# A change to a kernel

A Trainium2 kernel in raw Bass. Each change is traced through the code before it is run; then its result is given, and at the end why.

## The inputs

From the reference program:

~~~python
kernel_name = 'mk_flamingo_gated_d4_seqx_r4_c07a69'
~~~

The reference program's inputs, by name, type and shape:

~~~text
x: float32 [32, 112, 256]
ctx_1024: float32 [32, 375, 256]
mask_BxS2_bk0: bool [32, 375]
mask_BxSxS2_fk0: float32 [32, 112, 375]
mask_BxS2_bf1: bool [32, 375]
mask_BxSxS2_ik1: int32 [32, 112, 375]
g_xattn: float32 [4]
g_ffn: float32 [4]
L0_xattn_Wq: float32 [256, 256]
L0_xattn_bq: float32 [256]
L0_xattn_Wk: float32 [256, 256]
L0_xattn_bk: float32 [256]
L0_xattn_Wo: float32 [256, 256]
L0_xattn_bo: float32 [256]
L0_ffn_Wr: float32 [256, 8]
L0_ffn_norm_w: float32 [8, 256]
L0_ffn_Wg: float32 [8, 256, 512]
L0_ffn_Wu: float32 [8, 256, 512]
L0_ffn_Wd: float32 [8, 512, 256]
L0_ffn_f_norm: float32 [256]
L0_ffn_fWg: float32 [256, 128]
L0_ffn_fWu: float32 [256, 128]
L0_ffn_fWd: float32 [128, 256]
L1_ffn_ew: float32 [6, 3]
L1_ffn_act_w: float32 [6]
L1_ffn_We: float32 [20, 256, 256]
L1_ffn_be: float32 [20, 256]
L1_ffn_Wq: float32 [6, 256, 256]
L1_ffn_Wk: float32 [6, 256, 256]
L1_ffn_Wv: float32 [6, 256, 256]
L1_ffn_Wo: float32 [6, 256, 256]
L1_ffn_ln_g: float32 [256]
L1_ffn_ln_b: float32 [256]
L2_xattn_Wq: float32 [256, 256]
L2_xattn_bq: float32 [256]
L2_xattn_Wk: float32 [256, 256]
L2_xattn_bk: float32 [256]
L2_xattn_Wv: float32 [256, 256]
L2_xattn_bv: float32 [256]
L2_xattn_Wo: float32 [256, 256]
L2_xattn_bo: float32 [256]
L2_ffn_ternary_weight: int32 [256, 256]
L2_ffn_bias: float32 [256]
L2_ffn_act_scale: float32 []
L3_xattn_gamma: float32 [256]
L3_xattn_beta: float32 [256]
L3_ffn_router_w: float32 [8, 256]
L3_ffn_router_b: float32 [8]
L3_ffn_expert_weights: float32 [8, 256, 256]
~~~

## The kernel

This version passes the check below. Parts that the changes do not touch are left out, as marked.

~~~python
import concourse.bass as bass
from concourse import mybir
from itertools import count as counter
F32 = mybir.dt.float32
U32 = mybir.dt.uint32
I32 = mybir.dt.int32
U8 = mybir.dt.uint8
ALU = mybir.AluOpType
ACT = mybir.ActivationFunctionType
AX = mybir.AxisListType
B, S, D, L = 32, 112, 256, 375
P = 128
DC = D // P
KC = 3
KR = L // KC
NB = 8
ITERS = B // NB
BODY = 2 * NB
LN_EPS = 1e-5
# ... lines 20 to 23 left out
def sem(nc, name):
    return nc.alloc_semaphore(f"{name}_{next(SERIAL)}")
def sb(nc, name, shape, dtype):
    return nc.alloc_sbuf_tensor(f"{name}_{next(SERIAL)}", shape, dtype)
def batch(t, b):
    return t[:, bass.ds(b, 1), :].rearrange("p a d -> p (a d)")
def pipeline(count, stages):
    for t in range(count + max(lag for _, lag in stages)):
        for stage, lag in stages:
            if 0 <= t - lag < count:
                stage(t - lag)
# ... lines 35 to 41 left out
        def _(sp):
            sp.wait_ge(k.stored, 16 * (B // 2))
# ... lines 44 to 130 left out
def first_attention(k):
    nc = k.nc
    CT, XR, AHEAD, LAG = 4, 4, 10, 3
    with nc.cleanup_on_exit():
# ... lines 135 to 145 left out
        stats = sb(nc, "stats", [S, B, 6], F32)
        mean_var = sb(nc, "mean_var", [S, B, 2], F32)
        var_eps = sb(nc, "var_eps", [S, B], F32)
        rstd = sb(nc, "rstd", [S, B], F32)
        xn = sb(nc, "xn", [S, XR, D], F32)
        xn_t = sb(nc, "xn_t", [P, 2, DC, S], F32)
# ... lines 152 to 154 left out
        add = sb(nc, "add", [S, 2, L], F32)
        probs = sb(nc, "probs", [S, LAG, L], F32)
        neg_top = sb(nc, "neg_top", [S, LAG], F32)
        row_sum = sb(nc, "row_sum", [S, B], F32)
        gain = sb(nc, "gain", [S, B], F32)
# ... lines 160 to 163 left out
        GROUP = 4
# ... lines 165 to 189 left out
                    pool.tensor_scalar(var_eps[:, cut], mean_var[:, cut, 1], LN_EPS, None, ALU.add).then_inc(s["eps_added"], 1)
                    pool.wait_ge(s["eps_added"], g + 1)
                    pool.tensor_tensor(rstd[:, cut], var_eps[:, cut], k.neg_half[0:S, 0:GROUP], ALU.pow).then_inc(s["rstd_done"], 1)
# ... lines 193 to 229 left out
                def norm(j):
                    dve.wait_ge(s["rstd_done"], j // GROUP + 1)
                    dve.wait_ge(s["mean_done"], j + 1)
                    if j >= XR:
                        dve.wait_ge(s["xn_transposed"], j - XR + 1)
                    dve.tensor_scalar(xn[:, j % XR, :], batch(k.x_sb, j), mean_var[:, j, 0:1], rstd[:, j:j + 1], ALU.subtract, ALU.mult).then_inc(s["normed"], 1)
# ... lines 236 to 403 left out
def masked_attention(k, layer):
    nc = k.nc
    SCALE = D ** -0.5
    CT, MR, LAG, XR, AHEAD = 4, 4, 3, 4, 10
    mask_dram = k.inputs["mask_BxSxS2_fk0"] if layer == 1 else k.inputs["mask_BxSxS2_ik1"]
    with nc.cleanup_on_exit():
        mask_in = sb(nc, "mask_in", [S, MR, L], F32 if layer == 1 else I32)
        ctx_t = sb(nc, "ctx_t", [P, CT, DC, L], F32)
        stats = sb(nc, "stats", [S, B, 6], F32)
        mean_var = sb(nc, "mean_var", [S, B, 2], F32)
        var_eps = sb(nc, "var_eps", [S, B], F32)
        rstd = sb(nc, "rstd", [S, B], F32)
        xn = sb(nc, "xn", [S, XR, D], F32)
        xn_t = sb(nc, "xn_t", [P, 2, DC, S], F32)
        keep = sb(nc, "keep", [S, 2, L], F32)
        add = sb(nc, "add", [S, 2, L], F32)
        kept = sb(nc, "kept", [S, 2, L], F32)
        probs = sb(nc, "probs", [S, LAG, L], F32)
# ... lines 422 to 424 left out
        gain = sb(nc, "gain", [S, B], F32)
# ... lines 426 to 433 left out
        GROUP = 4
# ... lines 435 to 441 left out
        with nc.Block() as block:
# ... lines 443 to 467 left out
            def _(pool):
                def norm_scale(g):
                    cut = slice(g * GROUP, (g + 1) * GROUP)
                    pool.wait_ge(s["mean_done"], (g + 1) * GROUP)
                    pool.tensor_scalar(var_eps[:, cut], mean_var[:, cut, 1], LN_EPS, None, ALU.add).then_inc(s["eps_added"], 1)
                    pool.wait_ge(s["eps_added"], g + 1)
                    pool.tensor_tensor(rstd[:, cut], var_eps[:, cut], k.neg_half[0:S, 0:GROUP], ALU.pow).then_inc(s["rstd_done"], 1)
# ... lines 475 to 486 left out
                def out_scale(j):
                    cut = slice(j, j + 1)
# ... lines 489 to 506 left out
            def _(dve):
                def statistics(j):
                    dve.bn_stats(stats[:, j, :], batch(k.x_sb, j)).then_inc(s["stats_done"], 1)
                    dve.wait_ge(s["stats_done"], j + 1)
                    dve.bn_aggr(mean_var[:, j, :], stats[:, j, :]).then_inc(s["mean_done"], 1)
                def norm(j):
                    dve.wait_ge(s["rstd_done"], j // GROUP + 1)
                    dve.wait_ge(s["mean_done"], j + 1)
                    if j >= XR:
                        dve.wait_ge(s["xn_transposed"], j - XR + 1)
                    dve.tensor_scalar(xn[:, j % XR, :], batch(k.x_sb, j), mean_var[:, j, 0:1], rstd[:, j:j + 1], ALU.subtract, ALU.mult).then_inc(s["normed"], 1)
# ... lines 518 to 530 left out
                def row_gain(j):
                    cut = slice(j, j + 1)
# ... lines 533 to 591 left out
            def _(act):
                def copy_xn(j):
# ... lines 594 to 597 left out
                    act.activation(xn_t[:, u, :, :], k.ps[:, XNT + u, 0:DC * S].rearrange("p (c q) -> p c q", c=DC), ACT.Copy,
                                   scale=-SCALE).then_inc(s["xn_t_copied"], 1)
# ... lines 600 to 671 left out
GH = 2
# ... lines 673 to 688 left out
            def _(sp):
                for e in range(E):
                    sp.dma_start(w.wg[:, e, :, :], k.inputs["L0_ffn_Wg"][e].rearrange("(c p) f -> p c f", p=P)).then_inc(w.expert_loaded[e], 16)
                    sp.dma_start(w.wu[:, e, :, :], k.inputs["L0_ffn_Wu"][e].rearrange("(c p) f -> p c f", p=P)).then_inc(w.expert_loaded[e], 16)
                    sp.dma_start(w.wd[:, e, :, :], k.inputs["L0_ffn_Wd"][e].rearrange("(c p) d -> p c d", p=P)).then_inc(w.expert_loaded[e], 16)
# ... lines 694 to 706 left out
            def _(dve):
                dve.memset(w.counts[:, :], 0.0)
                dve.wait_ge(iota_ready, 2)
                dve.tensor_copy(w.iota[:, :], iota_i[:, :])
                dve.tensor_copy(w.base[:, :], base_i[:, :])
                dve.wait_ge(shared_loaded, 80)
                for c in range(DC):
                    dve.tensor_scalar(w.fwg[:, c, :], w.fwg[:, c, :], f_norm[:, c:c + 1], None, ALU.mult)
            @block.gpsimd
            def _(pool):
                pool.iota(iota_i[:, :], pattern=[[1, E]], base=0, channel_multiplier=0).then_inc(iota_ready, 1)
                pool.iota(base_i[:, :], pattern=[[CAPACITY, E]], base=0, channel_multiplier=0).then_inc(iota_ready, 1)
                pool.wait_ge(k.queue_zeroed, k.zero_dmas * 16)
def route_tokens(k, w):
    nc = k.nc
    with nc.cleanup_on_exit():
        stats = sb(nc, "stats", [S, G, 6], F32)
        mean_var = sb(nc, "mean_var", [S, G, 2], F32)
        var_eps = sb(nc, "var_eps", [S, G], F32)
        rstd = sb(nc, "rstd", [S, G], F32)
# ... lines 727 to 731 left out
        logits = sb(nc, "logits", [S, G, E], F32)
        top = sb(nc, "top", [S, G], F32)
        exps = sb(nc, "exps", [S, G, E], F32)
        total = sb(nc, "total", [S, G], F32)
        probs = sb(nc, "probs", [S, G, E], F32)
        best = sb(nc, "best", [S, G, 8], F32)
        best_at = sb(nc, "best_at", [S, G, 8], U32)
        best_f = sb(nc, "best_f", [S, G, 8], F32)
        route = sb(nc, "route", [S, TOP_K, G, E], F32)
        routes = sb(nc, "routes", [S, G, E], F32)
        before = sb(nc, "before", [S, G + 1, E], F32)
# ... lines 743 to 757 left out
        XT, SMALL, GATE, UP, DOWN = 0, 4, 0, 2, 4
# ... lines 759 to 768 left out
                def _(dve):
                    dve.memset(last_xr[:, :, :], 0.0)
                    dve.memset(put_f[:, :, :], DROPPED).then_inc(filled, 1)
                    dve.wait_ge(filled, 1)
                    dve.tensor_copy(put_at[:, :, :], put_f[:, :, :])
        with nc.Fori(0, B // G) as it, nc.cleanup_on_exit():
# ... lines 775 to 777 left out
            first = it * G
            with nc.Block() as block:
                @block.gpsimd
                def _(pool):
                    step = [0]
                    def link(ins):
                        step[0] += 1
                        ins.then_inc(s["scale_step"], 1)
                        pool.wait_ge(s["scale_step"], step[0])
                    half, neg_half = k.half[0:S, 0:G], k.neg_half[0:S, 0:G]
# ... lines 788 to 796 left out
                def _(dve):
                    step = [0]
                    def link(ins):
                        step[0] += 1
                        ins.then_inc(s["dve_step"], 1)
                        dve.wait_ge(s["dve_step"], step[0])
                    def each(col, width):
                        return col.unsqueeze(2).broadcast_to([S, G, width])
# ... lines 805 to 815 left out
                    dve.tensor_copy(xr_t[:, 0, :].rearrange("p (h t) -> p h t", h=GH), k.ps[:, XT:XT + GH, 0:HS]).then_inc(s["xt_copied"], 1)
# ... lines 817 to 822 left out
                    dve.sem_inc(s["exps_ready"], 1)
# ... lines 824 to 857 left out
                    tg = k.tg[0:S, 4:5]
# ... lines 859 to 897 left out
                def _(pe):
                    for j in range(G):
                        pe.wait_ge(s["normed"], j + 1)
                        h, at = divmod(j, G // GH)
# ... lines 902 to 929 left out
                def _(pool):
                    scatter(pool, scattered)
def run_experts(k, w):
# ... lines 933 to 935 left out
    with nc.cleanup_on_exit():
# ... lines 937 to 945 left out
        RT, GATE, UP, DOWN = 0, 2, 4, 6
# ... lines 947 to 1039 left out
def add_outputs(k, w):
    nc = k.nc
    with nc.cleanup_on_exit():
# ... lines 1043 to 1045 left out
        with nc.Fori(0, B // G) as it, nc.cleanup_on_exit():
            s = {n: sem(nc, n) for n in ("fetch_ready", "coef_ready", "added")}
            in_sb = [sem(nc, f"rows{j}_in_sb") for j in range(G)]
            first = it * G
# ... lines 1050 to 1061 left out
                            dve.scalar_tensor_tensor(x, fetched[:, r, j, :], coef[:, r, j:j + 1], x, ALU.mult, ALU.add).then_inc(s["added"], 1)
                @block.gpsimd
                def _(pool):
                    pool.wait_ge(s["fetch_ready"], 1)
                    for j in range(G):
                        for r in range(TOP_K):
                            pool.indirect_dma_start(fetched[:, r, j, :], None, k.outputs[:, :],
                                                    bass.IndirectOffsetOnAxis(ap=fetch[:, r, j:j + 1], axis=0)).then_inc(in_sb[j], 16)
# ... lines 1070 to 1076 left out
        w.norm = sb(nc, "norm", [P, E, DC], F32)
# ... lines 1078 to 1081 left out
        w.iota = sb(nc, "iota", [S, E], F32)
# ... lines 1083 to 1095 left out
PS = PAIR * S
STREAMS = NB // PAIR
HQ = HEADS // 4
NLN_EPS = 1e-6
def searched_edges():
    first = 0
# ... lines 1102 to 1108 left out
def searched_weights(k, w):
    nc = k.nc
    edges = searched_edges()
    RING = NODES - 1
    with nc.cleanup_on_exit():
# ... lines 1114 to 1129 left out
        we = sb(nc, "we", [P, RING, 3, DC, D], F32)
# ... lines 1131 to 1228 left out
def searched_network(k):
    nc = k.nc
    edges = searched_edges()
    with nc.cleanup_on_exit():
# ... lines 1233 to 1238 left out
        stats = sb(nc, "stats", [S, NB, 6], F32)
        mean_var = sb(nc, "mean_var", [S, NB, 2], F32)
        var_eps = sb(nc, "var_eps", [S, NB], F32)
        rstd = sb(nc, "rstd", [S, NB], F32)
# ... lines 1243 to 1250 left out
        xn = sb(nc, "xn", [S, PAIR, D], F32)
# ... lines 1252 to 1257 left out
        top = sb(nc, "top", [S, 4, PAIR * HQ], F32)
        probs = sb(nc, "probs", [S, 2, 4, PAIR * HQ, S], F32)
# ... lines 1260 to 1287 left out
        with nc.Block() as block:
# ... lines 1289 to 1323 left out
                pool.tensor_scalar(var_eps[:, :], mean_var[:, :, 1], LN_EPS, None, ALU.add).then_inc(s["eps_added"], 1)
                pool.wait_ge(s["eps_added"], 1)
                pool.tensor_tensor(rstd[:, :], var_eps[:, :], k.neg_half[0:S, 0:NB], ALU.pow).then_inc(s["rstd_done"], 1)
# ... lines 1327 to 1462 left out
            def _(pe):
# ... lines 1464 to 1518 left out
                def project_out(m):
# ... lines 1520 to 1525 left out
                    for a in range(DC):
                        cut = slice(a * P, (a + 1) * P)
# ... lines 1528 to 1547 left out
                def attend(m):
# ... lines 1549 to 1555 left out
                    for b in range(PAIR):
                        pe.wait_ge(s["probs_t_copied"], PAIR * m + b + 1)
                        for h in range(HEADS):
                            rows = slice(h % 4 * HD, (h % 4 + 1) * HD)
                            at = h // 4 * PS + b * S
# ... lines 1561 to 1588 left out
UNIT = 4
# ... lines 1590 to 1592 left out
def many_headed_weights(k, w):
    nc = k.nc
    with nc.cleanup_on_exit():
# ... lines 1596 to 1598 left out
        cut = sem(nc, "cut")
        step = sem(nc, "step")
# ... lines 1601 to 1609 left out
            def _(sp):
                for t, src in zip(raw, (k.inputs["L2_xattn_Wq"], k.inputs["L2_xattn_Wk"], k.inputs["L2_xattn_Wv"], k.inputs["L2_xattn_Wo"])):
                    sp.dma_start(t[:, :, :], src.rearrange("(c p) d -> p c d", p=P)).then_inc(loaded, 16)
                for j in range(2):
                    sp.dma_start(w.ctx_t[:, j, :, :], k.ctx_t_dram[j].rearrange("(c p) l -> p c l", p=P)).then_inc(w.ctx_t_loaded[j], 16)
                sp.dma_start(w.pad[:, :], k.inputs["mask_BxS2_bf1"].rearrange("(a b) k -> a (b k)", a=1).partition_broadcast(S)).then_inc(w.pad_loaded, 16)
            @block.scalar
            def _(act):
                act.dma_start(w.bq[:, :], column(k.inputs["L2_xattn_bq"])).then_inc(columns_loaded, 16)
                act.dma_start(w.bk[:, :], column(k.inputs["L2_xattn_bk"])).then_inc(columns_loaded, 16)
                act.dma_start(bv[:, :], column(k.inputs["L2_xattn_bv"])).then_inc(columns_loaded, 16)
                act.dma_start(w.gbo[:, :], row(k.inputs["L2_xattn_bo"]).partition_broadcast(S)).then_inc(columns_loaded, 16)
# ... lines 1622 to 1633 left out
                def link(ins):
                    n[0] += 1
                    ins.then_inc(step, 1)
                    dve.wait_ge(step, n[0])
# ... lines 1638 to 1662 left out
def many_headed_attention(k):
    nc = k.nc
    with nc.cleanup_on_exit():
# ... lines 1666 to 1677 left out
        stats = sb(nc, "stats", [S, 2, 6], F32)
        mean_var = sb(nc, "mean_var", [S, 2, 2], F32)
        var_eps = sb(nc, "var_eps", [S, 2], F32)
        rstd = sb(nc, "rstd", [S, 2], F32)
        xn = sb(nc, "xn", [S, 2, D], F32)
        xn_t = sb(nc, "xn_t", [P, DC, S], F32)
# ... lines 1684 to 1686 left out
        add = sb(nc, "add", [S, 2, L], F32)
        probs = sb(nc, "probs", [S, 3, UNIT, L], F32)
# ... lines 1689 to 1694 left out
        SCORE, PT, ATT, SMALL = 0, 4, 6, 7
# ... lines 1696 to 1701 left out
        with nc.Block() as block:
            @block.sync
            def _(sp):
                for j in range(2, B):
                    sp.wait_ge(s["v2_done"], j - 1)
                    sp.dma_start(w.ctx_t[:, j % 2, :, :], k.ctx_t_dram[j].rearrange("(c p) l -> p c l", p=P)).then_inc(w.ctx_t_loaded[j % 2], 16)
# ... lines 1708 to 1714 left out
                    pool.tensor_scalar(var_eps[:, u:u + 1], mean_var[:, u, 1:2], LN_EPS, None, ALU.add).then_inc(s["eps_added"], 1)
                    pool.wait_ge(s["eps_added"], j + 1)
                    pool.tensor_tensor(rstd[:, u:u + 1], var_eps[:, u:u + 1], k.neg_half[0:S, 0:1], ALU.pow).then_inc(s["rstd_done"], 1)
# ... lines 1718 to 1720 left out
                    pool.tensor_scalar(xn[:, u, :], x, mean_var[:, u, 0:1], rstd[:, u:u + 1], ALU.subtract, ALU.mult).then_inc(s["normed"], 1)
# ... lines 1722 to 1728 left out
            def _(dve):
                def statistics(j):
                    if j >= 2:
                        dve.wait_ge(s["normed"], j - 1)
                    dve.bn_stats(stats[:, j % 2, :], batch(k.x_sb, j)).then_inc(s["stats_done"], 1)
                    dve.wait_ge(s["stats_done"], j + 1)
                    dve.bn_aggr(mean_var[:, j % 2, :], stats[:, j % 2, :]).then_inc(s["mean_done"], 1)
# ... lines 1736 to 1741 left out
                def mask_scores(n):
# ... lines 1743 to 1747 left out
                    for h in range(UNIT):
                        dve.tensor_tensor_reduce(out=probs[:, u, h, :], in0=k.ps[0:S, SCORE + h, 0:L], in1=add[:, j % 2, :], scale=1.0, scalar=BIG,
                                                 op0=ALU.add, op1=ALU.min, accum_out=neg_top[:, u, h:h + 1]).then_inc(s["logits_done"], 1)
# ... lines 1751 to 1755 left out
                def norm_att(j):
                    raw = k.ps[0:S, SMALL, :].rearrange("p (h e) -> p h e", h=H2)
                    dve.wait_ge(s["raw_transposed"], j + 1)
                    dve.reciprocal(inv_sum[:, :], raw[:, :, HD2]).then_inc(s["inv_done"], 1)
# ... lines 1760 to 1770 left out
                def residual(j):
# ... lines 1772 to 1774 left out
                    dve.scalar_tensor_tensor(x, k.ps[0:S, SMALL, 0:D], k.tg[0:S, 2:3], x, ALU.mult, ALU.add).then_inc(s["residual_done"], 1)
# ... lines 1776 to 1791 left out
            def _(act):
                def exp(n, half):
                    u = n % 3
                    for h in range(2 * half, 2 * half + 2):
                        act.wait_ge(s["logits_done"], UNIT * n + h + 1)
                        act.activation(probs[:, u, h, :], probs[:, u, h, :], ACT.Exp, bias=neg_top[:, u, h:h + 1], scale=-1.0).then_inc(s["probs_done"], 1)
# ... lines 1798 to 1803 left out
                def copy_xn(j):
                    act.wait_ge(s["xn_transposed"], j + 1)
                    act.activation(xn_t[:, :, :], k.ps[:, SMALL, D:D + DC * S].rearrange("p (a t) -> p a t", a=DC), ACT.Copy).then_inc(s["xn_t_copied"], 1)
# ... lines 1807 to 1848 left out
            def _(pe):
                def scores(n):
# ... lines 1851 to 1854 left out
                    if n:
                        pe.wait_ge(s["logits_done"], UNIT * n)
# ... lines 1857 to 1898 left out
                def transpose_xn(j):
                    pe.wait_ge(s["normed"], j + 1)
# ... lines 1901 to 1973 left out
def ternary_layer(k):
    nc = k.nc
    with nc.cleanup_on_exit():
        w_t = sb(nc, "w_t", [P, DC, D], F32)
        gbias = sb(nc, "gbias", [S, D], F32)
        scale = sb(nc, "scale", [S, 1], F32)
        inv_scale = sb(nc, "inv_scale", [S, 1], F32)
        with nc.cleanup_on_exit():
# ... lines 1982 to 1988 left out
            with nc.Block() as block:
                @block.sync
                def _(sp):
                    sp.dma_start(ternary_i[:, :, :], k.inputs["L2_ffn_ternary_weight"].rearrange("(c p) d -> p c d", p=P)).then_inc(loaded, 16)
                    sp.dma_start(gbias[:, :], row(k.inputs["L2_ffn_bias"]).partition_broadcast(S)).then_inc(rows_loaded, 16)
                    sp.dma_start(scale[:, :], row(k.inputs["L2_ffn_act_scale"]).partition_broadcast(S)).then_inc(rows_loaded, 16)
                @block.vector
                def _(dve):
# ... lines 1997 to 1999 left out
                    dve.tensor_scalar(gbias[:, :], gbias[:, :], k.tg[0:S, 6:7], None, ALU.mult)
                    dve.tensor_scalar(scale[:, :], scale[:, :], 1e-5, None, ALU.max).then_inc(scale_cut, 1)
                    dve.wait_ge(scale_cut, 1)
                    dve.reciprocal(inv_scale[:, :], scale[:, :])
# ... lines 2004 to 2006 left out
                def _(pe):
                    pe.wait_ge(shifted, 1)
                    for a in range(DC):
                        for c in range(DC):
                            mm = pe.transpose(k.ps[:, 0, a * D + c * P:a * D + (c + 1) * P], ternary[:, c, a * P:(a + 1) * P], k.ident[:, :])
                    mm.then_inc(transposed, 1)
        stats = sb(nc, "stats", [S, BODY, 6], F32)
        mean_var = sb(nc, "mean_var", [S, BODY, 2], F32)
        var_eps = sb(nc, "var_eps", [S, BODY], F32)
        rstd = sb(nc, "rstd", [S, BODY], F32)
        steps_in = sb(nc, "steps_in", [S, 4, D], F32)
        number = sb(nc, "number", [S, 4, D], U32)
# ... lines 2019 to 2021 left out
        with nc.Fori(0, B // BODY) as it, nc.cleanup_on_exit():
            names = "stats_done mean_done eps_added rstd_done normed zeroed step quantized_done transposed copied out_done bias_added residual_done"
            s = {n: sem(nc, n) for n in names.split()}
            first = it * BODY
            with nc.Block() as block:
                @block.gpsimd
                def _(pool):
                    pool.wait_ge(s["mean_done"], BODY)
                    pool.tensor_scalar(var_eps[:, :], mean_var[:, :, 1], LN_EPS, None, ALU.add).then_inc(s["eps_added"], 1)
                    pool.wait_ge(s["eps_added"], 1)
                    pool.tensor_tensor(rstd[:, :], var_eps[:, :], k.neg_half[0:S, 0:BODY], ALU.pow).then_inc(s["rstd_done"], 1)
                    for j in range(BODY):
# ... lines 2034 to 2036 left out
                        x = batch(k.x_sb, first + j)
                        pool.wait_ge(s["normed"], j + 1)
                        pool.tensor_tensor(x, x, gbias[:, :], ALU.add).then_inc(s["bias_added"], 1)
                @block.vector
                def _(dve):
                    for j in range(BODY):
                        dve.bn_stats(stats[:, j, :], batch(k.x_sb, first + j)).then_inc(s["stats_done"], 1)
                    for j in range(BODY):
                        dve.wait_ge(s["stats_done"], j + 1)
                        dve.bn_aggr(mean_var[:, j, :], stats[:, j, :]).then_inc(s["mean_done"], 1)
                    dve.wait_ge(s["rstd_done"], 1)
                    dve.wait_ge(s["mean_done"], BODY)
# ... lines 2049 to 2052 left out
                    def quantize(j0):
                        group = range(j0, j0 + 4)
                        def each(step):
                            before = done[0]
                            for n, j in enumerate(group):
                                dve.wait_ge(s["step"], before - 3 + n)
                                step(j, steps_in[:, j % 4, :]).then_inc(s["step"], 1)
                                passed()
                        if j0:
                            dve.wait_ge(s["quantized_done"], j0)
                        for j in group:
                            dve.tensor_scalar(steps_in[:, j % 4, :], batch(k.x_sb, first + j), mean_var[:, j, 0:1], rstd[:, j:j + 1],
                                              ALU.subtract, ALU.mult).then_inc(s["normed"], 1)
                        for j in group:
                            t = steps_in[:, j % 4, :]
                            dve.wait_ge(s["normed"], j + 1)
                            dve.tensor_scalar(t, t, inv_scale[:, :], MAX_INT, ALU.mult, ALU.min).then_inc(s["step"], 1)
                            passed()
                        each(lambda j, t: dve.tensor_scalar(t, t, -MAX_INT, ROUND, ALU.max, ALU.add))
                        each(lambda j, t: dve.tensor_scalar(t, t, ROUND, scale[:, :], ALU.subtract, ALU.mult))
                        each(lambda j, t: dve.tensor_tensor(number[:, j % 4, :], t, t, ALU.is_equal))
                        for n, j in enumerate(group):
                            dve.wait_ge(s["step"], done[0] - 3 + n)
                            dve.wait_ge(s["zeroed"], j + 1)
                            dve.copy_predicated(quantized[:, j % 4, :], number[:, j % 4, :], steps_in[:, j % 4, :]).then_inc(s["quantized_done"], 1)
                    def residual(j0):
                        for j in range(j0, j0 + 4):
                            x = batch(k.x_sb, first + j)
                            dve.wait_ge(s["out_done"], j + 1)
                            dve.wait_ge(s["bias_added"], j + 1)
                            dve.scalar_tensor_tensor(x, k.ps[0:S, 2 + j % OUTS, 0:D], k.tg[0:S, 6:7], x, ALU.mult, ALU.add).then_inc(s["residual_done"], 1)
                    pipeline(BODY // 4, [(lambda g: quantize(4 * g), 0), (lambda g: residual(4 * g), 1)])
                @block.scalar
                def _(act):
                    for j in range(BODY):
                        act.wait_ge(s["transposed"], j + 1)
                        if j >= 2:
                            act.wait_ge(s["out_done"], j - 1)
                        act.activation(quantized_t[:, j % 2, :, :], k.ps[:, j % 2, 0:DC * S].rearrange("p (a t) -> p a t", a=DC),
                                       ACT.Copy).then_inc(s["copied"], 1)
                @block.tensor
                def _(pe):
                    def transpose(j):
                        pe.wait_ge(s["quantized_done"], j + 1)
                        if j >= 2:
                            pe.wait_ge(s["copied"], j - 1)
                        for a in range(DC):
                            mm = pe.transpose(k.ps[:, j % 2, a * S:(a + 1) * S], quantized[:, j % 4, a * P:(a + 1) * P], k.ident[0:S, 0:S])
                        mm.then_inc(s["transposed"], 1)
                    def product(j):
                        pe.wait_ge(s["copied"], j + 1)
                        if j >= OUTS:
                            pe.wait_ge(s["residual_done"], j - OUTS + 1)
                        for c in range(DC):
                            mm = pe.matmul(k.ps[0:S, 2 + j % OUTS, 0:D], quantized_t[:, j % 2, c, :], w_t[:, c, :], start=c == 0, stop=c == DC - 1)
                        mm.then_inc(s["out_done"], 1)
                    pipeline(BODY, [(transpose, 0), (product, 1)])
E3 = 8
WEIGHT_EPS = 1e-10
# ... lines 2112 to 2123 stand in the diff
            rw = sb(nc, "rw", [E3, D], F32)
            iota_i = sb(nc, "iota_i", [S, E3], I32)
            with nc.Block() as block:
# ... lines 2127 to 2134 stand in the diff
                    act.dma_start(rb[:, :], row(k.inputs["L3_ffn_router_b"]).partition_broadcast(S)).then_inc(router_loaded, 16)
                    act.wait_ge(router_loaded, 32)
                @block.gpsimd
                def _(pool):
                    pool.iota(iota_i[:, :], pattern=[[1, E3]], base=0, channel_multiplier=0).then_inc(iota_ready, 1)
                @block.vector
                def _(dve):
                    dve.wait_ge(iota_ready, 1)
                    dve.tensor_copy(iota[:, :], iota_i[:, :])
                    dve.wait_ge(transposed, 1)
                    dve.tensor_copy(rw_t[:, :, :], k.ps[:, 0, 0:DC * E3].rearrange("p (c e) -> p c e", c=DC))
                @block.tensor
                def _(pe):
                    pe.wait_ge(router_loaded, 32)
# ... lines 2149 to 2281 stand in the diff
        k.x_sb = sb(nc, "x_sb", [S, B, D], F32)
        k.ctx_sb = sb(nc, "ctx_sb", [KR, NB, KC, D], F32)
        k.ident = sb(nc, "ident", [P, P], F32)
        k.tri = sb(nc, "tri", [P, P], F32)
        k.ones = sb(nc, "ones", [P, P], F32)
        k.neg_half = sb(nc, "neg_half", [P, 16], F32)
        k.half = sb(nc, "half", [P, 16], F32)
        k.gates = sb(nc, "gates", [P, 8], F32)
        k.tg = sb(nc, "tg", [P, 8], F32)
        k.queue = nc.dram_tensor("queue", (ROWS, D), F32).ap()
        k.outputs = nc.dram_tensor("outputs", (ROWS, D), F32).ap()
        k.zeros = sb(nc, "zeros", [P, 2 * D], F32)
        k.zero_dmas = ROWS // (2 * P)
        k.stored = sem(nc, "stored")
        k.x_loaded = [sem(nc, f"x{j}_loaded") for j in range(NB)]
# ... lines 2297 to 2300 left out
        k.ps = nc.alloc_psum_tensor("ps", [P, 8, 512], F32)
# ... lines 2302 to 2310 left out
_INS = ["x", "ctx_1024", "mask_BxS2_bk0", "mask_BxSxS2_fk0", "mask_BxS2_bf1", "mask_BxSxS2_ik1", "g_xattn", "g_ffn",
# ... lines 2312 to 2316 left out
        "L3_ffn_router_w", "L3_ffn_router_b", "L3_ffn_expert_weights"]
# ... lines 2318 to 2324 left out
    k.inputs = {}
# ... lines 2326 to 2331 left out
        k.inputs[name] = ap
# ... lines 2333 to 2339 left out
~~~

## The check

Each version is built for the chip and then run in the instruction-level simulator with its race detector on. The run must end, and the outputs must be finite and agree with the reference within bounds. A version can fail by a data race, a semaphore race, a deadlock, NaN or inf, wrong values, a read of memory that it has not written, or a refusal by the build. The simulator fills memory that was never written with NaN and refuses most reads of bytes that still belong to an earlier tile. The race detector takes semaphore waits and drains, with what follows from them, as order. Queue order serves between TensorE's matmuls and transposes, except in the row-tile case below; on another engine it does not order a compute instruction's write after an earlier compute instruction's read, whatever the distance. It also counts as data races, when nothing orders them, two engines on one PSUM bank and 32-partition quadrant, reads included; two matmuls from different row tiles of one tiling mode into one bank and quadrant; and two Pool instructions in which different Q7 cores both read or both write the same 16 partitions, the cores being counted from each operand's start partition. A wait on an engine's compute instruction covers its earlier compute instructions. Most reads of SBUF or PSUM bytes last written under another tensor's name are refused, padding included.

## Change 1, to the kernel above

~~~diff
--- before.py
+++ after.py
@@ -2112,12 +2112,12 @@
 def routed_layer(k):
     nc = k.nc
     with nc.cleanup_on_exit():
-        we = sb(nc, "we", [P, E3, DC, D], F32)
+        we = sb(nc, "we", [P, DC, E3, D], F32)
         rw_t = sb(nc, "rw_t", [P, DC, E3], F32)
         rb = sb(nc, "rb", [S, E3], F32)
         iota = sb(nc, "iota", [S, E3], F32)
+        experts_loaded = sem(nc, "experts_loaded")
         with nc.cleanup_on_exit():
-            experts_loaded = sem(nc, "experts_loaded")
             router_loaded = sem(nc, "router_loaded")
             transposed = sem(nc, "transposed")
             iota_ready = sem(nc, "iota_ready")
@@ -2127,8 +2127,7 @@
                 @block.sync
                 def _(sp):
                     for e in range(E3):
-                        sp.dma_start(we[:, e, :, :], k.inputs["L3_ffn_expert_weights"][e].rearrange("(c p) d -> p c d", p=P)).then_inc(experts_loaded, 16)
-                    sp.wait_ge(experts_loaded, 16 * E3)
+                        sp.dma_start(we[:, :, e, :], k.inputs["L3_ffn_expert_weights"][e].rearrange("(c p) d -> p c d", p=P)).then_inc(experts_loaded, 16)
                 @block.scalar
                 def _(act):
                     act.dma_start(rw[:, :], k.inputs["L3_ffn_router_w"]).then_inc(router_loaded, 16)
@@ -2149,133 +2148,216 @@
                     for c in range(DC):
                         mm = pe.transpose(k.ps[:, 0, c * E3:(c + 1) * E3], rw[:, c * P:(c + 1) * P], k.ident[0:E3, 0:E3])
                     mm.then_inc(transposed, 1)
-        stats = sb(nc, "stats", [S, BODY, 6], F32)
-        mean_var = sb(nc, "mean_var", [S, BODY, 2], F32)
-        var_eps = sb(nc, "var_eps", [S, BODY], F32)
-        rstd = sb(nc, "rstd", [S, BODY], F32)
+        stats = sb(nc, "stats", [S, B, 6], F32)
+        mean_var = sb(nc, "mean_var", [S, B, 2], F32)
+        var_eps = sb(nc, "var_eps", [S, B], F32)
+        rstd = sb(nc, "rstd", [S, B], F32)
         xn = sb(nc, "xn", [S, 2, D], F32)
-        xn_t = sb(nc, "xn_t", [P, BODY, DC, S], F32)
-        logits = sb(nc, "logits", [S, BODY, E3], F32)
-        top = sb(nc, "top", [S, BODY], F32)
-        exps = sb(nc, "exps", [S, BODY, E3], F32)
-        total = sb(nc, "total", [S, BODY], F32)
-        probs = sb(nc, "probs", [S, BODY, E3], F32)
-        best = sb(nc, "best", [S, BODY, 8], F32)
-        best_at = sb(nc, "best_at", [S, BODY, 8], U32)
-        best_f = sb(nc, "best_f", [S, BODY, 8], F32)
-        route1 = sb(nc, "route1", [S, BODY, E3], F32)
-        weight = sb(nc, "weight", [S, BODY, E3], F32)
-        weight_sum = sb(nc, "weight_sum", [S, BODY], F32)
-        gain = sb(nc, "gain", [S, BODY], F32)
+        xn_t = sb(nc, "xn_t", [P, B, DC, S], F32)
+        logits = sb(nc, "logits", [S, B, E3], F32)
+        top = sb(nc, "top", [S, B], F32)
+        exps = sb(nc, "exps", [S, B, E3], F32)
+        total = sb(nc, "total", [S, B], F32)
+        probs = sb(nc, "probs", [S, B, E3], F32)
+        best = sb(nc, "best", [S, B, 8], F32)
+        best_at = sb(nc, "best_at", [S, B, 8], U32)
+        best_f = sb(nc, "best_f", [S, B, 8], F32)
+        route1 = sb(nc, "route1", [S, B, E3], F32)
+        weight = sb(nc, "weight", [S, B, E3], F32)
+        weight_sum = sb(nc, "weight_sum", [S, B], F32)
+        gain = sb(nc, "gain", [S, B], F32)
         XT, LOGITS, Y, YB = 0, 2, 3, 5
-        with nc.Fori(0, B // BODY) as it, nc.cleanup_on_exit():
-            names = ("stats_done mean_done eps_added rstd_done normed transposed xt_copied logits_done exps_ready exps_done dve_step "
-                     "expert_done added")
-            s = {n: sem(nc, n) for n in names.split()}
-            first = it * BODY
-            order = [(j + u, e) for j in range(0, BODY, 2) for e in range(E3) for u in range(2)]
-            with nc.Block() as block:
-                @block.sync
-                def _(sp):
-                    for j in range(0, BODY, 2):
-                        sp.wait_ge(s["added"], E3 * (j + 2))
-                        sp.dma_start(k.out[bass.ds(first + j, 2)].rearrange("b s d -> s b d"), k.x_sb[:, bass.ds(first + j, 2), :]).then_inc(k.stored, 16)
-                @block.gpsimd
-                def _(pool):
-                    pool.wait_ge(s["mean_done"], BODY)
-                    pool.tensor_scalar(var_eps[:, :], mean_var[:, :, 1], LN_EPS, None, ALU.add).then_inc(s["eps_added"], 1)
-                    pool.wait_ge(s["eps_added"], 1)
-                    pool.tensor_tensor(rstd[:, :], var_eps[:, :], k.neg_half[0:S, 0:BODY], ALU.pow).then_inc(s["rstd_done"], 1)
-                @block.vector
-                def _(dve):
-                    for j in range(BODY):
-                        dve.bn_stats(stats[:, j, :], batch(k.x_sb, first + j)).then_inc(s["stats_done"], 1)
-                    for j in range(BODY):
-                        dve.wait_ge(s["stats_done"], j + 1)
-                        dve.bn_aggr(mean_var[:, j, :], stats[:, j, :]).then_inc(s["mean_done"], 1)
-                    dve.wait_ge(s["rstd_done"], 1)
-                    dve.wait_ge(s["mean_done"], BODY)
-                    for j in range(BODY):
-                        if j >= 2:
-                            dve.wait_ge(s["transposed"], j - 1)
-                        dve.tensor_scalar(xn[:, j % 2, :], batch(k.x_sb, first + j), mean_var[:, j, 0:1], rstd[:, j:j + 1],
-                                          ALU.subtract, ALU.mult).then_inc(s["normed"], 1)
-                    step = [0]
-                    def link(ins):
-                        step[0] += 1
-                        ins.then_inc(s["dve_step"], 1)
-                        dve.wait_ge(s["dve_step"], step[0])
-                    def each(col):
-                        return col.unsqueeze(2).broadcast_to([S, BODY, E3])
-                    dve.wait_ge(s["logits_done"], BODY)
-                    link(dve.tensor_tensor(logits[:, :, :], k.ps[0:S, LOGITS, 0:BODY * E3].rearrange("p (g e) -> p g e", g=BODY),
+        HALVES = B // BODY
+        TWO = 2
+        names = ("stats_done mean_done eps_added rstd_done normed transposed xt_copied logits_done exps_ready exps_done dve_step "
+                 "best_found weights_done experts_done added")
+        s = {n: sem(nc, n) for n in names.split()}
+        with nc.Block() as block:
+            @block.sync
+            def _(sp):
+                for j in range(0, B, 2):
+                    sp.wait_ge(s["added"], E3 * (j + 2))
+                    sp.dma_start(k.out[j:j + 2].rearrange("b s d -> s b d"), k.x_sb[:, j:j + 2, :]).then_inc(k.stored, 16)
+            @block.gpsimd
+            def _(pool):
+                for g in range(HALVES):
+                    cut = slice(g * BODY, (g + 1) * BODY)
+                    pool.wait_ge(s["mean_done"], BODY * (g + 1))
+                    pool.tensor_scalar(var_eps[:, cut], mean_var[:, cut, 1], LN_EPS, None, ALU.add).then_inc(s["eps_added"], 1)
+                    pool.wait_ge(s["eps_added"], g + 1)
+                    pool.tensor_tensor(rstd[:, cut], var_eps[:, cut], k.neg_half[0:S, 0:BODY], ALU.pow).then_inc(s["rstd_done"], 1)
+            @block.vector
+            def _(dve):
+                step = [0]
+                def link(ins):
+                    step[0] += 1
+                    ins.then_inc(s["dve_step"], 1)
+                    dve.wait_ge(s["dve_step"], step[0])
+                def each(col):
+                    return col.unsqueeze(2).broadcast_to([S, BODY, E3])
+                def statistics(j):
+                    dve.bn_stats(stats[:, j, :], batch(k.x_sb, j)).then_inc(s["stats_done"], 1)
+                    if j:
+                        dve.wait_ge(s["stats_done"], j)
+                        dve.bn_aggr(mean_var[:, j - 1, :], stats[:, j - 1, :]).then_inc(s["mean_done"], 1)
+                def last_mean(j):
+                    dve.wait_ge(s["stats_done"], j + 1)
+                    dve.bn_aggr(mean_var[:, j, :], stats[:, j, :]).then_inc(s["mean_done"], 1)
+                def norm(j):
+                    dve.wait_ge(s["rstd_done"], j // BODY + 1)
+                    dve.wait_ge(s["mean_done"], j + 1)
+                    if j >= 2:
+                        dve.wait_ge(s["transposed"], j - 1)
+                    dve.tensor_scalar(xn[:, j % 2, :], batch(k.x_sb, j), mean_var[:, j, 0:1], rstd[:, j:j + 1], ALU.subtract, ALU.mult).then_inc(s["normed"], 1)
+                def shift_logits(g):
+                    cut = slice(g * BODY, (g + 1) * BODY)
+                    dve.wait_ge(s["logits_done"], BODY * (g + 1))
+                    link(dve.tensor_tensor(logits[:, cut, :], k.ps[0:S, LOGITS, 0:BODY * E3].rearrange("p (g e) -> p g e", g=BODY),
                                            rb[:, :].unsqueeze(1).broadcast_to([S, BODY, E3]), ALU.add))
-                    link(dve.tensor_reduce(top[:, :], logits[:, :, :], AX.X, ALU.max))
-                    link(dve.tensor_tensor(logits[:, :, :], logits[:, :, :], each(top[:, :]), ALU.subtract))
+                    link(dve.tensor_reduce(top[:, cut], logits[:, cut, :], AX.X, ALU.max))
+                    link(dve.tensor_tensor(logits[:, cut, :], logits[:, cut, :], each(top[:, cut]), ALU.subtract))
                     dve.sem_inc(s["exps_ready"], 1)
-                    dve.wait_ge(s["exps_done"], 1)
-                    link(dve.tensor_reduce(total[:, :], exps[:, :, :], AX.X, ALU.add))
-                    link(dve.reciprocal(total[:, :], total[:, :]))
-                    link(dve.tensor_tensor(probs[:, :, :], exps[:, :, :], each(total[:, :]), ALU.mult))
-                    for j in range(BODY):
-                        ins = dve.max(best[:, j, :], probs[:, j, :])
-                    link(ins)
-                    for j in range(BODY):
+                def normalise(g):
+                    cut = slice(g * BODY, (g + 1) * BODY)
+                    dve.wait_ge(s["exps_done"], g + 1)
+                    link(dve.tensor_reduce(total[:, cut], exps[:, cut, :], AX.X, ALU.add))
+                    link(dve.reciprocal(total[:, cut], total[:, cut]))
+                    link(dve.tensor_tensor(probs[:, cut, :], exps[:, cut, :], each(total[:, cut]), ALU.mult))
+                def find_best(j):
+                    dve.max(best[:, j, :], probs[:, j, :]).then_inc(s["best_found"], 1)
+                def find_places(g):
+                    dve.wait_ge(s["best_found"], BODY * (g + 1))
+                    for j in range(g * BODY, (g + 1) * BODY):
                         ins = dve.max_index(best_at[:, j, :], best[:, j, :], probs[:, j, :])
                     link(ins)
-                    link(dve.tensor_copy(best_f[:, :, :], best_at[:, :, :]))
-                    for j in range(BODY):
-                        ins = dve.tensor_scalar(route1[:, j, :], iota[:, :], best_f[:, j, 0:1], None, ALU.is_equal)
-                    link(ins)
-                    for j in range(BODY):
-                        ins = dve.scalar_tensor_tensor(weight[:, j, :], iota[:, :], best_f[:, j, 1:2], route1[:, j, :], ALU.is_equal, ALU.add)
-                    link(ins)
-                    link(dve.tensor_tensor(weight[:, :, :], weight[:, :, :], probs[:, :, :], ALU.mult))
-                    link(dve.tensor_reduce(total[:, :], weight[:, :, :], AX.X, ALU.add))
-                    link(dve.tensor_scalar(total[:, :], total[:, :], WEIGHT_EPS, None, ALU.add))
-                    link(dve.reciprocal(total[:, :], total[:, :]))
-                    link(dve.tensor_tensor(weight[:, :, :], weight[:, :, :], each(total[:, :]), ALU.mult))
-                    link(dve.tensor_reduce(weight_sum[:, :], weight[:, :, :], AX.X, ALU.add))
-                    link(dve.tensor_scalar(total[:, :], weight_sum[:, :], WEIGHT_EPS, None, ALU.max))
-                    link(dve.reciprocal(total[:, :], total[:, :]))
-                    link(dve.tensor_scalar(gain[:, :], weight_sum[:, :], WEIGHT_EPS, 1.0, ALU.mult, ALU.add))
-                    link(dve.tensor_tensor(gain[:, :], gain[:, :], total[:, :], ALU.mult))
-                    link(dve.tensor_scalar(gain[:, :], gain[:, :], k.tg[0:S, 7:8], None, ALU.mult))
-                    link(dve.tensor_tensor(weight[:, :, :], weight[:, :, :], each(gain[:, :]), ALU.mult))
-                    for n, (j, e) in enumerate(order):
-                        x = batch(k.x_sb, first + j)
-                        dve.wait_ge(s["expert_done"], n + 1)
-                        if n >= 2:
-                            dve.wait_ge(s["added"], n - 1)
-                        dve.scalar_tensor_tensor(x, k.ps[0:S, Y + n % YB, 0:D], weight[:, j, e:e + 1], x, ALU.mult, ALU.add).then_inc(s["added"], 1)
-                @block.scalar
-                def _(act):
-                    for j in range(BODY):
+                    cut = slice(g * BODY, (g + 1) * BODY)
+                    link(dve.tensor_copy(best_f[:, cut, :], best_at[:, cut, :]))
+                def pick(g):
+                    cut = slice(g * BODY, (g + 1) * BODY)
+                    every = iota[:, :].unsqueeze(1).broadcast_to([S, BODY, E3])
+                    dve.tensor_tensor(route1[:, cut, :], every, each(best_f[:, cut, 0]), ALU.is_equal)
+                    link(dve.tensor_tensor(weight[:, cut, :], every, each(best_f[:, cut, 1]), ALU.is_equal))
+                    link(dve.tensor_tensor(weight[:, cut, :], weight[:, cut, :], route1[:, cut, :], ALU.add))
+                    link(dve.tensor_tensor(weight[:, cut, :], weight[:, cut, :], probs[:, cut, :], ALU.mult))
+                    link(dve.tensor_reduce(total[:, cut], weight[:, cut, :], AX.X, ALU.add))
+                    link(dve.tensor_scalar(total[:, cut], total[:, cut], WEIGHT_EPS, None, ALU.add))
+                    link(dve.reciprocal(total[:, cut], total[:, cut]))
+                    link(dve.tensor_tensor(weight[:, cut, :], weight[:, cut, :], each(total[:, cut]), ALU.mult))
+                def scale(g):
+                    cut = slice(g * BODY, (g + 1) * BODY)
+                    link(dve.tensor_reduce(weight_sum[:, cut], weight[:, cut, :], AX.X, ALU.add))
+                    link(dve.tensor_scalar(total[:, cut], weight_sum[:, cut], WEIGHT_EPS, None, ALU.max))
+                    link(dve.reciprocal(total[:, cut], total[:, cut]))
+                    link(dve.tensor_scalar(gain[:, cut], weight_sum[:, cut], WEIGHT_EPS, 1.0, ALU.mult, ALU.add))
+                    link(dve.tensor_tensor(gain[:, cut], gain[:, cut], total[:, cut], ALU.mult))
+                    link(dve.tensor_scalar(gain[:, cut], gain[:, cut], k.tg[0:S, 7:8], None, ALU.mult))
+                    dve.tensor_tensor(weight[:, cut, :], weight[:, cut, :], each(gain[:, cut]), ALU.mult).then_inc(s["weights_done"], 1)
+                def add_experts(j):
+                    for e in range(0, E3, TWO):
+                        for t in range(TWO):
+                            for u in range(2):
+                                n = (j // 2 * E3 + e + t) * 2 + u
+                                x = batch(k.x_sb, j + u)
+                                if t == 0:
+                                    dve.wait_ge(s["experts_done"], (j // 2 * (E3 // TWO) + e // TWO) * 2 + u + 1)
+                                if n >= 2:
+                                    dve.wait_ge(s["added"], n - 1)
+                                at = (j // 2 * (E3 // TWO) + e // TWO) * 2 + u
+                                dve.scalar_tensor_tensor(x, k.ps[0:S, Y + at % YB, t * D:(t + 1) * D], weight[:, j + u, e + t:e + t + 1], x,
+                                                         ALU.mult, ALU.add).then_inc(s["added"], 1)
+                for j in range(BODY):
+                    statistics(j)
+                last_mean(BODY - 1)
+                for j in range(BODY):
+                    norm(j)
+                shift_logits(0)
+                normalise(0)
+                for j in range(BODY):
+                    find_best(j)
+                find_places(0)
+                pick(0)
+                scale(0)
+                dve.wait_ge(s["weights_done"], 1)
+                for j in range(0, BODY, 2):
+                    add_experts(j)
+                    if j < 4:
+                        for i in range(BODY + 4 * j, BODY + 4 * j + 8):
+                            dve.bn_stats(stats[:, i, :], batch(k.x_sb, i)).then_inc(s["stats_done"], 1)
+                        for i in range(BODY + 4 * j, BODY + 4 * j + 8):
+                            dve.wait_ge(s["stats_done"], i + 1)
+                            dve.bn_aggr(mean_var[:, i, :], stats[:, i, :]).then_inc(s["mean_done"], 1)
+                    elif j < 8:
+                        for i in range(BODY + 4 * (j - 4), BODY + 4 * (j - 4) + 8):
+                            norm(i)
+                    elif j == 8:
+                        shift_logits(1)
+                    elif j == 10:
+                        normalise(1)
+                        for i in range(BODY, B):
+                            find_best(i)
+                    elif j == 12:
+                        find_places(1)
+                        pick(1)
+                    elif j == 14:
+                        scale(1)
+                dve.wait_ge(s["weights_done"], 2)
+                for j in range(BODY, B, 2):
+                    add_experts(j)
+            @block.scalar
+            def _(act):
+                for g in range(HALVES):
+                    cut = slice(g * BODY, (g + 1) * BODY)
+                    for j in range(g * BODY, (g + 1) * BODY):
                         act.wait_ge(s["transposed"], j + 1)
                         act.activation(xn_t[:, j, :, :], k.ps[:, XT + j % 2, 0:DC * S].rearrange("p (a t) -> p a t", a=DC), ACT.Copy).then_inc(s["xt_copied"], 1)
-                    act.wait_ge(s["exps_ready"], 1)
-                    act.activation(exps[:, :, :], logits[:, :, :], ACT.Exp).then_inc(s["exps_done"], 1)
-                @block.tensor
-                def _(pe):
-                    def transpose(j):
-                        pe.wait_ge(s["normed"], j + 1)
-                        if j >= 2:
-                            pe.wait_ge(s["xt_copied"], j - 1)
-                        for a in range(DC):
-                            mm = pe.transpose(k.ps[:, XT + j % 2, a * S:(a + 1) * S], xn[:, j % 2, a * P:(a + 1) * P], k.ident[0:S, 0:S])
-                        mm.then_inc(s["transposed"], 1)
-                    def route(j):
-                        pe.wait_ge(s["xt_copied"], j + 1)
-                        for c in range(DC):
-                            mm = pe.matmul(k.ps[0:S, LOGITS, j * E3:(j + 1) * E3], xn_t[:, j, c, :], rw_t[:, c, :], start=c == 0, stop=c == DC - 1)
-                        mm.then_inc(s["logits_done"], 1)
-                    pipeline(BODY, [(transpose, 0), (route, 1)])
-                    for n, (j, e) in enumerate(order):
-                        if n >= YB:
-                            pe.wait_ge(s["added"], n - YB + 1)
-                        for c in range(DC):
-                            mm = pe.matmul(k.ps[0:S, Y + n % YB, 0:D], xn_t[:, j, c, :], we[:, e, c, :], start=c == 0, stop=c == DC - 1)
-                        mm.then_inc(s["expert_done"], 1)
+                    act.wait_ge(s["exps_ready"], g + 1)
+                    act.activation(exps[:, cut, :], logits[:, cut, :], ACT.Exp).then_inc(s["exps_done"], 1)
+            @block.tensor
+            def _(pe):
+                def transpose(j):
+                    pe.wait_ge(s["normed"], j + 1)
+                    if j >= 2:
+                        pe.wait_ge(s["xt_copied"], j - 1)
+                    for a in range(DC):
+                        mm = pe.transpose(k.ps[:, XT + j % 2, a * S:(a + 1) * S], xn[:, j % 2, a * P:(a + 1) * P], k.ident[0:S, 0:S])
+                    mm.then_inc(s["transposed"], 1)
+                def route(j):
+                    pe.wait_ge(s["xt_copied"], j + 1)
+                    if j >= BODY:
+                        pe.wait_ge(s["exps_ready"], j // BODY)
+                    at = j % BODY * E3
+                    for c in range(DC):
+                        mm = pe.matmul(k.ps[0:S, LOGITS, at:at + E3], xn_t[:, j, c, :], rw_t[:, c, :], start=c == 0, stop=c == DC - 1)
+                    mm.then_inc(s["logits_done"], 1)
+                def experts(j):
+                    for e in range(0, E3, TWO):
+                        for u in range(2):
+                            at = (j // 2 * (E3 // TWO) + e // TWO) * 2 + u
+                            if at >= YB:
+                                before = at - YB
+                                pair, w = divmod(before, E3)
+                                pe.wait_ge(s["added"], pair * E3 * 2 + (w // 2 * TWO + TWO - 1) * 2 + w % 2 + 1)
+                            for c in range(DC):
+                                mm = pe.matmul(k.ps[0:S, Y + at % YB, :], xn_t[:, j + u, c, :], we[:, c, e:e + TWO, :].rearrange("p e d -> p (e d)"),
+                                               start=c == 0, stop=c == DC - 1)
+                            mm.then_inc(s["experts_done"], 1)
+                for j in range(BODY + 1):
+                    if j < BODY:
+                        transpose(j)
+                    if j:
+                        route(j - 1)
+                pe.wait_ge(experts_loaded, 16 * E3)
+                for j in range(0, BODY, 2):
+                    experts(j)
+                    if 4 <= j < 8:
+                        for i in range(BODY + 4 * (j - 4), BODY + 4 * (j - 4) + 8):
+                            transpose(i)
+                            if i > BODY:
+                                route(i - 1)
+                    elif j == 8:
+                        route(B - 1)
+                for j in range(BODY, B, 2):
+                    experts(j)
 def build(nc, k):
     k.nc = nc
     with nc.cleanup_on_exit(), nc.allow_non_contiguous_dma(reason="bias vectors as columns"):
~~~

### Trace

1. Hunks in the diff's order.
 - `we` becomes [P, DC, E3, D], and `experts_loaded` moves to the outer scope.
 - The sync engine loads into `we[:, :, e, :]` and drops its wait on `16 * E3`.
 - All per-token buffers grow from BODY to B.
 - `nc.Fori` is replaced by one block with HALVES = 2. New semaphores are `best_found`, `weights_done` and `experts_done`.
 - The store uses static `j:j + 2`; Pool runs two groups.
 - VectorE interleaves second-half routing with first-half adds.
 - ScalarE copies `xn_t` in two groups with an Exp after each.
 - TensorE computes two experts per matmul into banks 3 to 7 and interleaves the second half's transposes and routes.

2. Removed wait: does anything read `we` early? TensorE issues `pe.wait_ge(experts_loaded, 16 * E3)`, which is 128, before the first `experts(0)`. Eight DMAs add 16 each, so 128 means that all are complete. The Trainium skill says partial counts of DMAs sharing one semaphore prove nothing; this wait is on the full total. `we` and the semaphore live in the outer scope, so neither is released when the inner scope closes. Closed.

3. Layout and operands. `we[:, c, e:e + TWO, :]` joins e and d, which are adjacent: 2 × 256 = 512 contiguous elements. The destination `k.ps[0:S, Y + at % YB, :]` is 512 fp32, or 2 KiB. The Trainium skill's PSUM page limits a matmul output to one bank of 512 fp32, so this just fits. Banks are 3 + 0..4 = 3..7 of 8. The DMA destination [P, 2, 256] matches the source `p c d`.

4. Space. `xn_t` goes from 16·2·112·4 = 14336 to 28672 bytes per partition. The other growth is a few KiB; `x_sb` is 32768, `ctx_sb` 24576 and `we` 16384. Far from the limit.

5. Statistics. `statistics(j)` aggregates j-1 after `stats_done >= j`, and `last_mean(15)` finishes group 0, so `mean_done` is 16. Pool's group 0 waits 16. After `add_experts(0)` VectorE handles i = 16..23, and after `add_experts(2)` 24..31, so `mean_done` reaches 32 before `norm(16)` waits for `rstd_done >= 2`. Pool's slices 0:16 and 16:32 are disjoint, and its pow waits `eps_added >= g + 1`. `neg_half` has 16 columns, matching BODY.

6. `xn` slots. `norm(j)` waits `transposed >= j - 1`, so transpose j-2 has read the slot. For j = 18 that is 17, hence transpose 16. Transpose j waits `xt_copied >= j - 1`, so bank j % 2 has been drained. `xn_t` has a separate row per j.

7. LOGITS bank 2 is reused: can `route(16)` overwrite columns 0:8 before VectorE reads them? It waits `exps_ready >= 1`. The `sem_inc` follows three linked operations, each waited on, and the first of these reads the bank. The Trainium skill warns that a sequencer increment alone is no completion signal; here the preceding `dve.wait_ge(s["dve_step"], ...)` supplies completion. `shift_logits(1)` waits `logits_done >= 32`, after TensorE's last write of the bank. No bank conflict remains.

8. Counts in `add_experts`. With n = (j//2·8 + e + t)·2 + u in loop order e, t, u, trip j=0 gives 0,1,2,3, then 4 at e=2; j=2 starts at 16; the last is n = 255. `added >= n - 1` therefore covers n-2, the previous write of the same x. The `experts_done` wait at t=0 is at+1 for u=0 and u=1; t=1 reads the other half of the same two banks, already covered.

9. Y bank reuse. TensorE at `at` waits for `before = at - 5`. at=5 gives before 0, pair 0, w 0: value (0 + 1)·2 + 0 + 1 = 3. The last reader of bank slot 0 is t=1, u=0, n=2, whose increment makes 3. at=16 gives before 11, pair 1, w 3: 16 + (2 + 1)·2 + 1 + 1 = 24; the reader is e=2, t=1, u=1 in pair 1, n = (8 + 3)·2 + 1 = 23. at=127 gives before 122, pair 15, w 2: 240 + 6 + 0 + 1 = 247, and n = 246. Dividing by E3 = 8 is right because a pair makes 4·2 = 8 outputs. All agree.

10. Can the interleaving deadlock? `experts(4)` issues at = 16..23, the last waiting for an add of at 18, which lies in `add_experts(4)` and needs no output after 19. VectorE then runs `norm(16..23)`, while TensorE runs transposes 16..23 and routes 16..22. ScalarE has passed its group 0 Exp and copies freely. After j=6 come norms and transposes 24..31 and routes 23..30; after j=8 TensorE issues `route(31)` and VectorE waits `logits_done >= 32`. `route(31)` waits for copy 31 and for `exps_ready >= 1`, which `route(16)` has already passed. `exps_ready` becomes 2, ScalarE's second Exp runs, and `normalise(1)` at j=10 gets `exps_done >= 2`. No cycle.

11. Routing arithmetic. In `pick`, the unlinked `route1` write precedes a linked `weight` write; a wait on the later instruction covers the earlier one. `each(best_f[:, cut, 0])` is [S,16] broadcast to [S,16,8], the same shape as `every`. `find_places` waits `best_found` 16 and 32. `total` is rewritten only after linked readers. `weights_done >= 1` and `>= 2` precede the use of `weight` as a scalar operand. The result equals the old per-token comparisons.

12. Could an add overwrite x while an earlier VectorE read is open? `norm` and `bn_stats` reads precede linked operations in `shift_logits`, whose waits cover them, before that half's adds. Adds between the halves touch other tokens.

13. Store. Pair j ends at `added` = (j//2 + 1)·16 = 8·(j + 2), exactly the sync engine's threshold. Sixteen stores of 16 give 256, matching `16 * (B // 2)`. Second-half experts also follow `route(31)`, which waited for `xt_copied >= 32`, so every `xn_t` row is written.

14. Weighing: no fault was met. The riskiest new access is the two-expert matmul rewriting a Y bank, closed by `pe.wait_ge(s["added"], pair * E3 * 2 + ...)`. The forecast is that the version passes.

Verdict before the run: it passes the check (chance of passing: 92 in 100).

### Result

The version passed the check. It also gave the right result on a Trainium2 chip.

## Why change 1 passed

A near version failed with a data race:

~~~text
RaceCondition: Single-core race (core 0)
READ(best_611) without proper synchronization with prior op WRITE(best_611) which is DVE instruction #4091, but this READ is only synchronized with DVE instructions through #4090.
Prior Instruction I-34724 : DVE Max wait:S[dve_step_628]>=6 out=[dt.float32@best_611_set:[[256, 112], [1, 8]]] in=[dt.float32@probs_610_set:[[256, 112], [1, 8]]] 
Current Instruction I-34740 : DVE MaxIndex out=[dt.uint32@best_at_612_set:[[256, 112], [1, 8]]] in=[dt.float32@best_611_set:[[256, 112], [1, 8]], dt.float32@probs_610_set:[[256, 112], [1, 8]]] 
~~~

From that version to this one:

~~~diff
--- before.py
+++ after.py
@@ -2171,5 +2171,5 @@
         TWO = 2
         names = ("stats_done mean_done eps_added rstd_done normed transposed xt_copied logits_done exps_ready exps_done dve_step "
-                 "weights_done experts_done added")
+                 "best_found weights_done experts_done added")
         s = {n: sem(nc, n) for n in names.split()}
         with nc.Block() as block:
@@ -2225,6 +2225,7 @@
                     link(dve.tensor_tensor(probs[:, cut, :], exps[:, cut, :], each(total[:, cut]), ALU.mult))
                 def find_best(j):
-                    dve.max(best[:, j, :], probs[:, j, :])
+                    dve.max(best[:, j, :], probs[:, j, :]).then_inc(s["best_found"], 1)
                 def find_places(g):
+                    dve.wait_ge(s["best_found"], BODY * (g + 1))
                     for j in range(g * BODY, (g + 1) * BODY):
                         ins = dve.max_index(best_at[:, j, :], best[:, j, :], probs[:, j, :])
~~~

In this change the easiest order to lose is between `dve.max(best[:, j, :], ...)` and `dve.max_index(best_at[:, j, :], best[:, j, :], ...)`, both on the vector engine. The earlier kernel ran the sixteen maxima and then `link(ins)`, whose wait on the last covered the rest. The change splits this into `find_best(j)` and `find_places(g)`, and that link disappears.

The order now comes from `.then_inc(s["best_found"], 1)` on each maximum and `dve.wait_ge(s["best_found"], BODY * (g + 1))`: 16 for the first half, 32 for the second.

The near version lacks exactly these lines. Its message names `Max` I-34724, waiting for `dve_step` 6 (three links in `shift_logits`, three in `normalise`), and `MaxIndex` I-34740, sixteen ids later: likely the first maximum and the first place of half 0. The reader is ordered only through #4090, and the writer is #4091.

The deciding rule, from the check: queue order off TensorE gives no order, so a same-engine read after a write needs a wait or an explicit drain. The Trainium skill's VectorE page agrees that the DRAIN does not make such a read safe, though it measured that one intervening operation removed the stale read. Here fifteen would lie between, so harm on a chip is not run.

The trace in hindsight. The forecast was right. Step 11 decided it: "`find_places` waits `best_found` 16 and 32" is the line that the near version lacks, though the step does not say that it replaces the removed `link(ins)` after the maxima, and step 14 ranks the Y bank rewrite as riskier.

The counts hold on recount: `added` thresholds 3, 24 and 247 against readers n = 2, 23 and 246, last n = 255, and stores totalling 256.

Step 4's "Far from the limit" rested on a total that the printed lines do not give; the pass settles that the build fits. The simulator pass also settles the interleaving of step 10, and the chip run gave the right result.

To carry over. When a change splits a vector-engine loop that ended in a waited-on instruction, check that each later read of its output, on the same engine too, still has a wait that covers the last write.
